# A change to a kernel

A Trainium2 kernel in raw Bass. Each change is traced through the code before it is run; then its result is given, and at the end why.

## The inputs

From the reference program:

~~~python
kernel_name = 'mk_adaln_d1_jaxref_r8_4ab6e0'
~~~

The reference program's inputs, by name, type and shape:

~~~text
L0_attn_x: float32 [4, 512, 128]
L0_attn_WQ: float32 [128, 128]
L0_attn_WK: float32 [128, 128]
L0_attn_WV: float32 [128, 128]
L0_attn_WO: float32 [128, 128]
L0_ffn_wf: float32 [128, 128]
L0_ffn_uf: float32 [128, 128]
L0_ffn_bf: float32 [128]
L0_ffn_wi: float32 [128, 128]
L0_ffn_ui: float32 [128, 128]
L0_ffn_bi: float32 [128]
L0_ffn_wc: float32 [128, 128]
L0_ffn_uc: float32 [128, 128]
L0_ffn_bc: float32 [128]
L0_ffn_wo: float32 [128, 128]
L0_ffn_uo: float32 [128, 128]
L0_ffn_bo: float32 [128]
L0_ffn_in_c: float32 [128]
L0_c: float32 [4, 128]
L0_wmod: float32 [128, 768]
~~~

## The kernel

This version passes the check below.

~~~python
from contextlib import ExitStack
import concourse.bass as bass
from concourse import mybir
F32 = mybir.dt.float32
BF16 = mybir.dt.bfloat16
ALU = mybir.AluOpType
ACT = mybir.ActivationFunctionType
AX_X = mybir.AxisListType.X
P = 128
B, S, D = 4, 512, 128
H = 16
DK = D // H
NT = S // P
HG = 4
GB = H // HG
G = B * GB
NBANK = 10
SCALE = float(DK) ** -0.5
EPS = 1e-5
MASKED = -3.0e38
TWO_ONES = 1.001937866210938
Q_PART = (0, 0, 0, 1, 1, 2)
K_PART = (0, 1, 2, 0, 1, 0)
MAX_ROW = DK * len(Q_PART)
CW = 32
EXP_LAG, PV_LAG = 18, 30
def work_order():
    work = [(-60, "crow", 0), (-54, "silu", 0), (-48, "mod", 0), (-46, "wide", 0), (-35, "ga", 0), (-34, "mod2", 0),
            (-33, "floor", 0)]
    work += [(1, "bias", 0), (3, "w_in", 0), (6, "w_state", 0)]
    for b in range(B):
        t = GB * NBANK * b
        if b == 0:
            work += [(-58 + i, "stat1", i) for i in range(NT)] + [(-52 + i, "apply1", i) for i in range(NT)]
            work += [(-55, "aggr1", b), (-45, "lnT1", b), (-40, "q", b), (-39, "mid_q", b), (-38, "k", b)]
            work += [(-37, "mid_k", b), (-37, "stack", b), (-36, "v", b)]
        elif b == 1:
            work += [(-44, "stat1", NT + i) for i in range(NT)] + [(-30, "apply1", NT + i) for i in range(NT)]
            work += [(-43, "aggr1", b), (-29, "lnT1", b), (-20, "q", b), (-19, "mid_q", b), (-18, "k", b)]
            work += [(-17, "mid_k", b), (-17, "stack", b), (-16, "v", b)]
        else:
            e = t - 54
            work += [(e + i, "stat1", NT * b + i) for i in range(NT)] + [(e + 11 + i, "apply1", NT * b + i) for i in range(NT)]
            work += [(e + 4, "aggr1", b), (e + 17, "lnT1", b), (e + 20, "q", b), (e + 21, "mid_q", b), (e + 23, "k", b)]
            work += [(e + 24, "mid_k", b), (t - 22, "stack", b), (t - 13, "v", b)]
        work += [(t + 75 + i, "stat2", NT * b + i) for i in range(NT)] + [(t + 83 + i, "apply2", NT * b + i) for i in range(NT)]
        work += [(t + 71, "attnT", b), (t + 74, "wo", b), (t + 79, "aggr2", b)]
        if b < B - 1:
            work += [(t + 88, "lnT2", b), (t + 92, "gate_f", b), (t + 94, "forget", b), (t + 97, "gate_i", b)]
            work += [(t + 103, "gate_c", b), (t + 105, "state", b)]
    for g in range(G):
        t = NBANK * g
        work += [(t + 10, "max_parts", g), (t + 13, "maxT", g)]
        work += [(t + PV_LAG + 8, "out_copy", g), (t + PV_LAG + 10, "outT", g)]
    return sorted(work, key=lambda w: w[0])
WORK = work_order()
STEPS = range(WORK[0][0], WORK[-1][0] + 1)
SHARED = ("crow", "mod", "mod2", "bias", "w_in", "w_state", "ga", "lnT1", "q", "k", "v", "maxT", "outT", "attnT", "wo", "lnT2",
          "gate_f", "gate_i", "gate_c")
LAST_SHARED = [("lnT2", B - 1), ("last_h", B - 1), ("last_y", B - 1)]
SHARED_AT = {w: n for n, w in enumerate([w[1:] for w in WORK if w[1] in SHARED] + LAST_SHARED)}
NORMS = [(w[1][-1], w[2]) for w in WORK if w[1] in ("aggr1", "aggr2")]
def work_at(t):
    return [w[1:] for w in WORK if w[0] == t]
def attention_at(t, lag):
    g, k = divmod(t - lag, NBANK)
    return (g, k) if 0 <= g < G else None
def exp_bank(k):
    pair, j = divmod(k, NBANK // 2)
    a, b = 2 * pair, 2 * pair + 1
    return ([(a, 0, 0, 512)], [(b, 0, 0, 512)], [(a, 1, 0, 384), (a, 3, 384, 128)],
            [(b, 1, 0, 384), (b, 3, 384, 128)], [(a, 2, 0, 256), (b, 2, 256, 256)])[j]
def max_bank(k):
    pair, j = divmod(k, NBANK // 2)
    a, b = 2 * pair, 2 * pair + 1
    return ([(a, 3, 0, 512)], [(b, 3, 0, 512)], [(a, 2, 0, 384), (a, 0, 384, 128)],
            [(b, 2, 0, 384), (b, 0, 384, 128)], [(a, 1, 0, 256), (b, 1, 256, 256)])[j]
def strip(h, j):
    return next((k, c0) for k in range(NBANK) for hh, jj, c0, _ in exp_bank(k) if (hh, jj) == (h, j))
def adaln_block(nc, x, WQ, WK, WV, WO, wf, uf, bf, wi, ui, bi, wc, uc, bc, wo, uo, bo, in_c, c, wmod, out):
    ctx = ExitStack()
    with ctx:
        def sb(name, shape, dt=F32):
            return ctx.enter_context(nc.sbuf_tensor(name, shape, dt))
        def sem(name):
            return ctx.enter_context(nc.semaphore(name))
        parts_dram = nc.dram_tensor("parts", [B, 2, 3, DK, H, S], BF16, kind="Internal")
        x_sb = sb("x_sb", [P, B, NT, D])
        x2_sb = sb("x2_sb", [P, B, NT, D])
        w_qkv = sb("w_qkv", [P, 3, D])
        wo_sb = sb("wo_sb", [P, D])
        wo_gated = sb("wo_gated", [P, B, D])
        ffn_w = sb("ffn_w", [P, 8, D])
        ffn_wT = sb("ffn_wT", [P, 8, D])
        wmod_sb = sb("wmod_sb", [P, 6 * D])
        c_rows = sb("c_rows", [B, D])
        c_cols = sb("c_cols", [P, B])
        bias_rows = sb("bias_rows", [5, D])
        bias_cols = sb("bias_cols", [P, 5])
        half_bias = sb("half_bias", [P, 2])
        silu_sb = sb("silu_sb", [P, 3, B])
        silu_wide = sb("silu_wide", [P, B, P])
        mod = sb("mod", [P, 6, B])
        gb_sb = sb("gb_sb", [P, 3, B])
        ga_sb = sb("ga_sb", [P, 3, B * D])
        ident = sb("ident", [P, P])
        ident_b = sb("ident_b", [P, P], BF16)
        mask = sb("mask", [P, S], BF16)
        m_half = sb("m_half", [P, NT])
        two_ones = sb("two_ones", [P, 1])
        stats = sb("stats", [P, 2, NT, 6])
        meanvar = sb("meanvar", [P, 2, NT, 2])
        rstd = sb("rstd", [P, 2, 2, NT])
        z_sb = sb("z_sb", [P, 2, NT, D])
        hT = sb("hT", [P, S])
        h2T = sb("h2T", [P, B, S])
        rem = sb("rem", [P, 2, S])
        parts = sb("parts_sb", [P, 2, 3, S], BF16)
        Qst = sb("Qst", [P, 2, H, S], BF16)
        Kst = sb("Kst", [P, 2, H, S], BF16)
        Vst = sb("Vst", [P, 2, NT, H, CW])
        negm = sb("negm", [P, 2, HG, NT])
        mrest = sb("mrest", [P, HG * NT])
        mparts = sb("mparts", [P, 2, 3, HG * NT], BF16)
        mrow = sb("mrow", [3 * HG * NT, 2, P], BF16)
        Pr = sb("Pr", [P, 2, NBANK, 512])
        oT = sb("oT", [P, 2, S])
        recip = sb("recip", [P, NT * HG])
        attn = sb("attn", [P, NT, D])
        attnT = sb("attnT", [P, S])
        gates = sb("gates", [P, 3, S])
        state2 = sb("state2", [P, S])
        fc, ig = ga_sb[:, 1], ga_sb[:, 2]
        h_out, hg = Pr[:, 0, 0:B], Pr[:, 0, B:2 * B]
        y_sb = Pr[:, 1, 0:B].rearrange("p b (i d) -> p b i d", i=NT)
        def bank(name):
            return ctx.enter_context(nc.psum_tensor(name, [P, 512], F32))
        ps_max = [bank(f"ps_max{n}") for n in range(3)]
        ps_exp = [bank(f"ps_exp{n}") for n in range(2)]
        ps_out = bank("ps_out")
        ps_shared = [bank(f"ps_shared{n}") for n in range(2)]
        ps_gate = ps_max
        ps_h = [ps_exp[0], ps_exp[1], ps_out, ps_shared[SHARED_AT["last_h", B - 1] % 2]]
        ps_y = [*ps_max, ps_shared[SHARED_AT["last_y", B - 1] % 2]]
        x_in = [sem(f"x_in{b}") for b in range(B)]
        c_in, bias_in, wmod_in, w_in, ffnw_in, wo_in = (sem(n) for n in ("c_in", "bias_in", "wmod_in", "w_in", "ffnw_in", "wo_in"))
        ident_made, consts_made, qst_clear, kst_set, v_ones = (sem(n) for n in ("ident_made", "consts_made", "qst_clear", "kst_set", "v_ones"))
        shared_filled = sem("shared_filled")
        shared_drained = [sem("shared_drained0"), sem("shared_drained1")]
        max_filled, max_drained = sem("max_filled"), sem("max_drained")
        exp_filled, exp_drained = sem("exp_filled"), sem("exp_drained")
        masked = sem("masked")
        out_filled, out_drained = sem("out_filled"), sem("out_drained")
        max_split, mrow_stored = sem("max_split"), [sem("mrow_in0"), sem("mrow_in1")]
        parts_hi, parts_mid, parts_lo = sem("parts_hi"), sem("parts_mid"), sem("parts_lo")
        parts_out = [[sem(f"parts_out_{o}{p}") for p in range(3)] for o in "qk"]
        stack_in = [sem("stack_in0"), sem("stack_in1")]
        first_heads_in = sem("first_heads_in")
        ln_tile, ln_stats, ln_rstd, ln_z = (sem(n) for n in ("ln_tile", "ln_stats", "ln_rstd", "ln_z"))
        silu_tanh, silu_ready, gate_copied = sem("silu_tanh"), sem("silu_ready"), sem("gate_copied")
        wo_ready, wide_ready = sem("wo_ready"), sem("wide_ready")
        state_ready, forget_ready = sem("state_ready"), sem("forget_ready")
        gate_filled, gate_ready = sem("gate_filled"), sem("gate_ready")
        pair_made, small_made = sem("pair_made"), sem("small_made")
        h_filled, h_ready, hg_ready, y_filled, y_ready, y_out = (sem(n) for n in ("h_filled", "h_ready", "hg_ready", "y_filled", "y_ready", "y_out"))
        dve_step, pool_step, act_step = sem("dve_step"), sem("pool_step"), sem("act_step")
        def wait_filled(eng, kind, n):
            eng.wait_ge(shared_filled, SHARED_AT[kind, n] + 1)
        def shared_bank(kind, n):
            return ps_shared[SHARED_AT[kind, n] % 2]
        def drained_by(kind, n):
            return shared_drained[SHARED_AT[kind, n] % 2]
        def wait_drained(eng, kind, n):
            eng.wait_ge(drained_by(kind, n), SHARED_AT[kind, n] // 2 + 1)
        def stacks_loaded(b):
            return 16 * (6 * (b // 2 + 1) + b // 2)
        RUNS = [(0, 3), (3, 2), (5, 1)]
        def stacks_ready(eng, g):
            b = g // GB
            if g == 0:
                eng.wait_ge(first_heads_in, 16 * 6)
            else:
                eng.wait_ge(stack_in[b % 2], stacks_loaded(b))
        block = ctx.enter_context(nc.Block())
        @block.sync
        def _(sp):
            def store_part(b, op, part):
                sp.wait_ge((parts_hi, parts_mid, parts_lo)[part], 2 * b + op + 1)
                sp.dma_start(parts_dram[b, op, part].rearrange("d h s -> h d s"), parts[:, op, part]).then_inc(parts_out[op][part], 16)
            def load_run(b, op, run, h0, h1, done):
                t, many = RUNS[run]
                rows, part = slice(DK * t, DK * (t + many)), run if op == 0 else many - 1
                sp.wait_ge(parts_out[op][part], 16 * (b + 1))
                if op == 0:
                    src = parts_dram[b, 0, run, :, h0:h1].rearrange("d h s -> d (h s)").unsqueeze(0).broadcast_to([many, DK, (h1 - h0) * S])
                else:
                    src = parts_dram[b, 1, 0:many, :, h0:h1].rearrange("t d h s -> (t d) (h s)")
                sp.dma_start((Qst, Kst)[op][rows, b % 2, h0:h1], src).then_inc(done, 16)
            sp.dma_start(x_sb[:, 0], x[0].rearrange("(i p) d -> p i d", p=P)).then_inc(x_in[0], 16)
            for n, w in enumerate((WQ, WK, WV)):
                sp.dma_start(w_qkv[:, n], w[:, :]).then_inc(w_in, 16)
            sp.dma_start(x_sb[:, 1], x[1].rearrange("(i p) d -> p i d", p=P)).then_inc(x_in[1], 16)
            sp.dma_start(wo_sb[:], WO[:, :]).then_inc(wo_in, 16)
            for n, v in enumerate((bf, bi, bc, bo, in_c)):
                sp.dma_start(bias_rows[n:n + 1, :], v.rearrange("(a n) -> a n", a=1)).then_inc(bias_in, 16)
            for i, w in enumerate((wf, wi, wc, wo, uf, ui, uc, uo)):
                sp.dma_start(ffn_w[:, i], w[:, :]).then_inc(ffnw_in, 16)
            for t in STEPS:
                for kind, n in work_at(t):
                    if kind == "stack":
                        for part in range(3):
                            store_part(n, 0, part)
                        if n == 1:
                            for b in range(2, B):
                                sp.dma_start(x_sb[:, b], x[b].rearrange("(i p) d -> p i d", p=P)).then_inc(x_in[b], 16)
                        store_part(n, 1, 0)
                        if n < 2:
                            sp.wait_ge(qst_clear, n + 1)
                            sp.wait_ge(kst_set, n + 1)
                        else:
                            sp.wait_ge(exp_filled, NBANK * GB * (n - 1))
                            sp.dma_start(Qst[MAX_ROW:MAX_ROW + 3, n % 2], Qst[96:99, n % 2]).then_inc(stack_in[n % 2], 16)
                        first, done = (HG, first_heads_in) if n == 0 else (H, stack_in[n % 2])
                        load_run(n, 0, 0, 0, first, done)
                        store_part(n, 1, 1)
                        load_run(n, 0, 1, 0, first, done)
                        store_part(n, 1, 2)
                        load_run(n, 0, 2, 0, first, done)
                        for run in (2, 1, 0):
                            load_run(n, 1, run, 0, first, done)
                        if n == 0:
                            for op, run in ((0, 0), (0, 1), (0, 2), (1, 2), (1, 1), (1, 0)):
                                load_run(n, op, run, first, H, stack_in[0])
                    elif kind == "maxT":
                        wait_drained(sp, "maxT", n)
                        if n >= 2:
                            sp.wait_ge(mrow_stored[n % 2], 16 * (n // 2))
                        b, h = n // GB, HG * (n % GB)
                        sp.dma_start(Qst[MAX_ROW:MAX_ROW + 3, b % 2, h:h + HG, :], mrow[:, n % 2]).then_inc(mrow_stored[n % 2], 16)
            for b in range(B):
                sp.wait_ge(y_ready, b + 1)
                sp.dma_start(out[b].rearrange("(i p) d -> p i d", p=P), y_sb[:, b]).then_inc(y_out, 16)
            sp.wait_ge(y_out, 16 * B)
        @block.gpsimd
        def _(pool):
            steps = [0]
            def link(ins):
                steps[0] += 1
                ins.then_inc(pool_step, 1)
                pool.wait_ge(pool_step, steps[0])
            nc.gpsimd.memset(two_ones[:], TWO_ONES).then_inc(pair_made, 1)
            link(nc.gpsimd.memset(ident[:], 0.0))
            nc.gpsimd.affine_select(out=ident[:], in_=ident[:], compare_op=ALU.not_equal, fill=1.0, base=0,
                                    pattern=[[-1, P]], channel_multiplier=1).then_inc(ident_made, 1)
            nc.gpsimd.memset(Qst[:, 0].rearrange("p h s -> p (h s)").bitcast(F32), 0.0).then_inc(qst_clear, 1)
            nc.gpsimd.memset(m_half[:], -0.5).then_inc(small_made, 1)
            pool.wait_ge(small_made, 1)
            for t in STEPS:
                for kind, n in work_at(t):
                    if kind in ("aggr1", "aggr2"):
                        m = NORMS.index((kind[-1], n))
                        pool.wait_ge(ln_stats, m + 1)
                        link(nc.gpsimd.tensor_scalar(rstd[:, m % 2, 0], meanvar[:, m % 2, :, 1], EPS, None, ALU.add))
                        nc.gpsimd.tensor_tensor(out=rstd[:, m % 2, 1], in0=rstd[:, m % 2, 0], in1=m_half[:],
                                                op=ALU.pow).then_inc(ln_rstd, 1)
                        if (kind, n) == ("aggr1", 0):
                            link(nc.gpsimd.memset(mask[:], 0.0))
                            nc.gpsimd.tensor_copy(ident_b[:], ident[:])
                            nc.gpsimd.affine_select(out=mask[:], in_=mask[:], compare_op=ALU.is_ge, fill=MASKED, base=S - P,
                                                    pattern=[[-1, S]], channel_multiplier=1).then_inc(consts_made, 1)
                        elif (kind, n) == ("aggr1", 1):
                            link(nc.gpsimd.memset(Vst[:], 0.0))
                            nc.gpsimd.memset(Vst[:, :, :, :, DK:DK + 1], 1.0).then_inc(v_ones, 1)
                            nc.gpsimd.memset(Qst[:, 1].rearrange("p h s -> p (h s)").bitcast(F32), 0.0).then_inc(qst_clear, 1)
                    elif kind in ("mid_q", "mid_k") and n:
                        op = "qk".index(kind[-1])
                        pool.wait_ge(parts_mid, 2 * n + op + 1)
                        nc.gpsimd.tensor_tensor(out=parts[:, op, 2], in0=rem[:, op], in1=parts[:, op, 1],
                                                op=ALU.subtract).then_inc(parts_lo, 1)
                    elif kind == "max_parts":
                        pool.wait_ge(max_drained, NBANK * (n + 1))
                        if n >= 2:
                            wait_filled(pool, "maxT", n - 2)
                        if n:
                            pool.wait_ge(max_split, n)
                        m, mp = negm[:, n % 2].rearrange("p h i -> p (h i)"), mparts[:, n % 2]
                        link(nc.gpsimd.tensor_copy(mp[:, 0], m))
                        link(nc.gpsimd.tensor_tensor(out=mrest[:], in0=m, in1=mp[:, 0], op=ALU.subtract))
                        link(nc.gpsimd.tensor_copy(mp[:, 1], mrest[:]))
                        nc.gpsimd.tensor_tensor(out=mp[:, 2], in0=mrest[:], in1=mp[:, 1], op=ALU.subtract).then_inc(max_split, 1)
                at = attention_at(t, EXP_LAG)
                if at and at[1] % 5 == 4:
                    g, k = at
                    pool.wait_ge(exp_drained, NBANK * g + k + 1)
                    first = Pr[:, g % 2, k - 4:k]
                    for blocks in (first[:, :, 0:P], first[:, 2:4, 384:512],
                                   Pr[:, g % 2, k].rearrange("p (h q) -> p h q", h=2)[:, :, 0:P]):
                        last = nc.gpsimd.affine_select(out=blocks, in_=blocks, compare_op=ALU.is_ge, fill=0.0, base=0,
                                                       pattern=[[0, blocks.shape[1]], [1, P]], channel_multiplier=-1)
                    last.then_inc(masked, 1)
        @block.scalar
        def _(act):
            def tanh_gate(out_, src, i):
                return nc.scalar.activation(out_, src, ACT.Tanh, scale=0.5 if i < 2 else 1.0,
                                            bias=half_bias[:, i:i + 1] if i < 2 else bias_cols[:, 2:3])
            act.dma_start(c_rows[:], c[:, :]).then_inc(c_in, 16)
            act.dma_start(wmod_sb[:], wmod[:, :]).then_inc(wmod_in, 16)
            nc.scalar.preload_act_table(ACT.Exp)
            def set_key_rows(b):
                act.wait_ge(pair_made, 1)
                nc.scalar.activation(Kst[:, b].rearrange("p h s -> p (h s)").bitcast(F32),
                                     two_ones[:, 0:1].broadcast_to([P, H * S // 2]), ACT.Copy).then_inc(kst_set, 1)
            for t in STEPS:
                for kind, n in work_at(t):
                    if kind == "out_copy":
                        act.wait_ge(out_filled, n + 1)
                        if n >= 2:
                            wait_filled(act, "outT", n - 2)
                        nc.scalar.activation(oT[:, n % 2], ps_out[:], ACT.Copy).then_inc(out_drained, 1)
                    if kind not in SHARED or kind in ("mod", "mod2", "ga", "outT", "wo"):
                        continue
                    src, done = shared_bank(kind, n), drained_by(kind, n)
                    wait_filled(act, kind, n)
                    if kind == "crow":
                        nc.scalar.activation(c_cols[:], src[:, 0:B], ACT.Copy).then_inc(done, 1)
                        wait_drained(act, kind, n)
                        nc.scalar.activation(silu_sb[:, 0], c_cols[:], ACT.Tanh, scale=0.5).then_inc(silu_tanh, 1)
                        set_key_rows(0)
                    elif kind == "bias":
                        nc.scalar.activation(bias_cols[:], src[:, 0:5], ACT.Copy).then_inc(done, 1)
                        wait_drained(act, kind, n)
                        nc.scalar.activation(half_bias[:], bias_cols[:, 0:2], ACT.Copy, scale=0.5).then_inc(act_step, 1)
                    elif kind == "w_in":
                        nc.scalar.activation(ffn_wT[:, 0:4].rearrange("p n m -> p (n m)"), src[:], ACT.Copy).then_inc(done, 1)
                    elif kind == "w_state":
                        nc.scalar.activation(ffn_wT[:, 4:8].rearrange("p n m -> p (n m)"), src[:], ACT.Copy, scale=0.5).then_inc(done, 1)
                    elif kind == "lnT1":
                        wait_drained(act, "mod", 0)
                        if n:
                            wait_filled(act, "v", n - 1)
                        nc.scalar.activation(hT[:], src[:], ACT.Identity, scale=mod[:, 1, n:n + 1],
                                             bias=mod[:, 0, n:n + 1]).then_inc(done, 1)
                    elif kind in ("q", "k"):
                        op = "qk".index(kind)
                        if n:
                            act.wait_ge(parts_out[op][0], 16 * n)
                        nc.scalar.activation(parts[:, op, 0], src[:], ACT.Copy).then_inc(parts_hi, 1)
                        if (kind, n) == ("k", 0):
                            set_key_rows(1)
                    elif kind == "v":
                        act.wait_ge(v_ones, 1)
                        if n >= 2:
                            act.wait_ge(out_filled, GB * (n - 1))
                        nc.scalar.activation(Vst[:, n % 2, :, :, 0:DK], src[:].rearrange("p (i h d) -> p i h d", i=NT, d=DK),
                                             ACT.Copy).then_inc(done, 1)
                    elif kind == "maxT":
                        if n >= 2:
                            act.wait_ge(mrow_stored[n % 2], 16 * (n // 2))
                        nc.scalar.activation(mrow[:, n % 2], src[0:3 * HG * NT, 0:P // 2].bitcast(BF16), ACT.Copy).then_inc(done, 1)
                    elif kind == "attnT":
                        if n:
                            wait_filled(act, "wo", n - 1)
                        nc.scalar.activation(attnT[:], src[:], ACT.Copy).then_inc(done, 1)
                    elif kind == "lnT2":
                        wait_drained(act, "mod2", 0)
                        nc.scalar.activation(h2T[:, n], src[:], ACT.Identity, scale=mod[:, 4, n:n + 1],
                                             bias=mod[:, 3, n:n + 1]).then_inc(done, 1)
                    else:
                        i = "fic".index(kind[-1])
                        if (kind, n) == ("gate_f", 0):
                            act.wait_ge(act_step, 1)
                        act.wait_ge(state_ready, n + 2)
                        tanh_gate(gates[:, i], src[:], i).then_inc(done, 1)
                at = attention_at(t, EXP_LAG)
                if at:
                    g, k = at
                    if k == 0 and g >= 2:
                        act.wait_ge(out_filled, g - 1)
                    act.wait_ge(exp_filled, NBANK * g + k + 1)
                    nc.scalar.activation(Pr[:, g % 2, k], ps_exp[(NBANK * g + k) % 2][:], ACT.Exp, scale=SCALE).then_inc(exp_drained, 1)
            n = B - 1
            wait_filled(act, "lnT2", n)
            nc.scalar.activation(h2T[:, n], shared_bank("lnT2", n)[:], ACT.Identity, scale=mod[:, 4, n:n + 1],
                                 bias=mod[:, 3, n:n + 1]).then_inc(drained_by("lnT2", n), 1)
            act.wait_ge(state_ready, B + 1)
            for i in range(3):
                act.wait_ge(gate_filled, i + 1)
                tanh_gate(gates[:, i], ps_gate[i][:], i).then_inc(gate_ready, 1)
            for t in range(B):
                act.wait_ge(h_filled, t + 1)
                nc.scalar.activation(h_out[:, t], ps_h[t][:], ACT.Tanh, bias=bias_cols[:, 3:4]).then_inc(h_ready, 1)
        @block.vector
        def _(dve):
            steps = [0]
            def link(ins):
                steps[0] += 1
                ins.then_inc(dve_step, 1)
                dve.wait_ge(dve_step, steps[0])
            def signed_floor(out_, gate, sign, magnitude):
                link(nc.vector.tensor_scalar(sign, gate, 0.0, 2.0, ALU.is_ge, ALU.mult))
                link(nc.vector.scalar_tensor_tensor(out=magnitude, in0=gate, scalar=-1.0, in1=gate, op0=ALU.mult, op1=ALU.max))
                link(nc.vector.tensor_scalar(magnitude, magnitude, 0.25, None, ALU.max))
                link(nc.vector.scalar_tensor_tensor(out=out_, in0=sign, scalar=1.0, in1=magnitude, op0=ALU.subtract, op1=ALU.mult))
            def times_forget():
                nc.vector.scalar_tensor_tensor(out=fc[:], in0=gates[:, 0], scalar=1.0, in1=state2[:],
                                               op0=ALU.add, op1=ALU.mult).then_inc(forget_ready, 1)
            def new_state(n):
                link(nc.vector.scalar_tensor_tensor(out=ig[:], in0=gates[:, 1], scalar=1.0, in1=gates[:, 2], op0=ALU.add, op1=ALU.mult))
                dve.wait_ge(forget_ready, n + 1)
                nc.vector.scalar_tensor_tensor(out=state2[:], in0=fc[:], scalar=0.5, in1=ig[:], op0=ALU.mult,
                                               op1=ALU.add).then_inc(state_ready, 1)
            for t in STEPS:
                for kind, n in work_at(t):
                    if kind in ("mod", "mod2", "ga", "wo", "outT"):
                        wait_filled(dve, kind, n)
                        src, done = shared_bank(kind, n), drained_by(kind, n)
                    if kind == "silu":
                        dve.wait_ge(silu_tanh, 1)
                        link(nc.vector.scalar_tensor_tensor(out=silu_sb[:, 1], in0=silu_sb[:, 0], scalar=1.0, in1=c_cols[:],
                                                            op0=ALU.add, op1=ALU.mult))
                        nc.vector.tensor_scalar(silu_sb[:, 2], silu_sb[:, 1], 0.5, None, ALU.mult).then_inc(silu_ready, 1)
                    elif kind in ("mod", "mod2"):
                        m = 0 if kind == "mod" else 3
                        nc.vector.tensor_scalar(mod[:, m + 1], src[:, (m + 1) * B:(m + 2) * B], 1.0, None, ALU.add)
                        if kind == "mod2":
                            nc.vector.tensor_copy(mod[:, 5], src[:, 5 * B:6 * B]).then_inc(gate_copied, 1)
                        nc.vector.tensor_copy(mod[:, m], src[:, m * B:(m + 1) * B]).then_inc(done, 1)
                        if kind == "mod2":
                            dve.wait_ge(gate_copied, 1)
                            signed_floor(gb_sb[:, 2], mod[:, 5], gb_sb[:, 0], gb_sb[:, 1])
                    elif kind == "wide":
                        dve.wait_ge(silu_ready, 1)
                        for b in range(B):
                            last = nc.vector.tensor_copy(silu_wide[:, b], silu_sb[:, 2, b:b + 1].broadcast_to([P, P]))
                        last.then_inc(wide_ready, 1)
                        nc.vector.memset(state2[:], 0.0).then_inc(state_ready, 1)
                    elif kind == "bias":
                        dve.wait_ge(state_ready, 1)
                        wait_drained(dve, kind, n)
                        nc.vector.tensor_scalar(state2[:], state2[:], bias_cols[:, 4:5], 2.0, ALU.add, ALU.mult).then_inc(state_ready, 1)
                    elif kind == "ga":
                        nc.vector.tensor_copy(ga_sb[:, 0], src[:]).then_inc(done, 1)
                    elif kind == "floor":
                        wait_drained(dve, "ga", n)
                        signed_floor(ga_sb[:, 0], ga_sb[:, 0], ga_sb[:, 1], ga_sb[:, 2])
                        dve.wait_ge(wo_in, 16)
                        for b in range(B):
                            last = nc.vector.tensor_tensor(out=wo_gated[:, b], in0=wo_sb[:], in1=ga_sb[:, 0, b * D:(b + 1) * D], op=ALU.mult)
                        last.then_inc(wo_ready, 1)
                    elif kind in ("stat1", "stat2"):
                        b, i = divmod(n, NT)
                        m = NORMS.index((kind[-1], b))
                        if i == 0 and kind == "stat1":
                            dve.wait_ge(x_in[b], 16)
                        if i == 0 and kind == "stat2":
                            wait_drained(dve, "wo", b)
                        if i == 0 and m >= 2:
                            dve.wait_ge(ln_rstd, m - 1)
                        src = x_sb if kind == "stat1" else x2_sb
                        nc.vector.bn_stats(stats[:, m % 2, i], src[:, b, i]).then_inc(ln_tile, 1)
                    elif kind in ("aggr1", "aggr2"):
                        m = NORMS.index((kind[-1], n))
                        dve.wait_ge(ln_tile, NT * (m + 1))
                        for i in range(NT):
                            last = nc.vector.bn_aggr(meanvar[:, m % 2, i], stats[:, m % 2, i])
                        last.then_inc(ln_stats, 1)
                    elif kind in ("apply1", "apply2"):
                        b, i = divmod(n, NT)
                        m = NORMS.index((kind[-1], b))
                        src = x_sb if kind == "apply1" else x2_sb
                        if i == 0:
                            dve.wait_ge(ln_rstd, m + 1)
                            if m >= 2:
                                wait_filled(dve, "lnT" + NORMS[m - 2][0], NORMS[m - 2][1])
                        nc.vector.tensor_scalar(z_sb[:, m % 2, i], src[:, b, i], meanvar[:, m % 2, i, 0:1],
                                                rstd[:, m % 2, 1, i:i + 1], ALU.subtract, ALU.mult).then_inc(ln_z, 1)
                    elif kind in ("q", "k"):
                        op = "qk".index(kind)
                        dve.wait_ge(parts_hi, 2 * n + op + 1)
                        if n:
                            dve.wait_ge(parts_lo, 2 * n)
                        nc.vector.tensor_tensor(out=rem[:, op], in0=shared_bank(kind, n)[:], in1=parts[:, op, 0],
                                                op=ALU.subtract).then_inc(drained_by(kind, n), 1)
                    elif kind in ("mid_q", "mid_k"):
                        op = "qk".index(kind[-1])
                        wait_drained(dve, kind[-1], n)
                        if n:
                            dve.wait_ge(parts_out[op][1], 16 * n)
                            dve.wait_ge(parts_out[op][2], 16 * n)
                        nc.vector.tensor_copy(parts[:, op, 1], rem[:, op]).then_inc(parts_mid, 1)
                        if n == 0:
                            dve.wait_ge(parts_mid, op + 1)
                            nc.vector.tensor_tensor(out=parts[:, op, 2], in0=rem[:, op], in1=parts[:, op, 1],
                                                    op=ALU.subtract).then_inc(parts_lo, 1)
                    elif kind == "outT":
                        prod = src[:].rearrange("p (i c v) -> p i c v", i=NT, v=CW)
                        if n and n % GB == 0:
                            wait_filled(dve, "attnT", n // GB - 1)
                        if n:
                            wait_drained(dve, "outT", n - 1)
                        r = recip[:].rearrange("p (i c) -> p i c", i=NT)
                        link(nc.vector.reciprocal(r, prod[:, :, :, DK]))
                        h = HG * DK * (n % GB)
                        nc.vector.tensor_tensor(out=attn[:, :, h:h + HG * DK].rearrange("p i (c v) -> p i c v", v=DK),
                                                in0=prod[:, :, :, 0:DK], in1=r.unsqueeze(3).broadcast_to([P, NT, HG, DK]),
                                                op=ALU.mult).then_inc(done, 1)
                    elif kind == "wo":
                        nc.vector.tensor_tensor(out=x2_sb[:, n].rearrange("p i d -> p (i d)"), in0=src[:],
                                                in1=x_sb[:, n].rearrange("p i d -> p (i d)"), op=ALU.add).then_inc(done, 1)
                    elif kind == "forget":
                        dve.wait_ge(state_ready, n + 2)
                        wait_drained(dve, "gate_f", n)
                        times_forget()
                    elif kind == "state":
                        wait_drained(dve, "gate_i", n)
                        wait_drained(dve, "gate_c", n)
                        new_state(n)
                at = attention_at(t, 0)
                if at:
                    g, k = at
                    if k == 0 and g == 0:
                        dve.wait_ge(consts_made, 1)
                    if k == 0 and g >= 2:
                        dve.wait_ge(max_split, g - 1)
                    dve.wait_ge(max_filled, NBANK * g + k + 1)
                    pb = ps_max[(NBANK * g + k) % 3]
                    m = negm[:, g % 2]
                    for h, i, c0, w in max_bank(k):
                        last = nc.vector.tensor_tensor_reduce(
                            out=pb[:, c0:c0 + w], in0=pb[:, c0:c0 + w], in1=mask[:, S - w:S], scale=-1.0, scalar=-MASKED,
                            op0=ALU.add, op1=ALU.min, accum_out=m[:, h, i:i + 1])
                    last.then_inc(max_drained, 1)
            dve.wait_ge(state_ready, B + 1)
            dve.wait_ge(gate_ready, 1)
            times_forget()
            dve.wait_ge(gate_ready, 3)
            new_state(B - 1)
            for t in range(B + 1):
                if t < B:
                    dve.wait_ge(h_ready, t + 1)
                    nc.vector.tensor_scalar(hg[:, t], h_out[:, t], gb_sb[:, 2, t:t + 1], None, ALU.mult).then_inc(hg_ready, 1)
                if t:
                    dve.wait_ge(y_filled, t)
                    nc.vector.tensor_tensor(out=y_sb[:, t - 1].rearrange("p i d -> p (i d)"), in0=ps_y[t - 1][:],
                                            in1=x2_sb[:, t - 1].rearrange("p i d -> p (i d)"), op=ALU.add).then_inc(y_ready, 1)
        @block.tensor
        def _(pe):
            def fills(ins):
                ins.then_inc(shared_filled, 1)
            def take_shared(kind, n):
                at = SHARED_AT[kind, n]
                if at >= 2:
                    pe.wait_ge(shared_drained[at % 2], at // 2)
                return shared_bank(kind, n)
            def transpose_norm(which, n):
                m = NORMS.index((which, n))
                pb = take_shared("lnT" + which, n)
                for i in range(NT):
                    pe.wait_ge(ln_z, NT * m + i + 1)
                    last = nc.tensor.transpose(pb[:, P * i:P * (i + 1)], z_sb[:, m % 2, i], ident[:])
                fills(last)
            for t in STEPS:
                at = attention_at(t, 0)
                if at:
                    g, k = at
                    b, h0 = g // GB, HG * (g % GB)
                    if k == 0:
                        stacks_ready(pe, g)
                    n = NBANK * g + k
                    if n >= 3:
                        pe.wait_ge(max_drained, n - 2)
                    pb = ps_max[n % 3]
                    for h, i, c0, w in max_bank(k):
                        last = nc.tensor.matmul(pb[:, c0:c0 + w], Qst[:, b % 2, h0 + h, P * i:P * (i + 1)], Kst[:, b % 2, h0 + h, 0:w],
                                                start=True, stop=True)
                    last.then_inc(max_filled, 1)
                for kind, n in work_at(t):
                    if kind not in SHARED:
                        continue
                    if kind in ("lnT1", "lnT2"):
                        transpose_norm(kind[-1], n)
                        continue
                    pb = take_shared(kind, n)
                    if kind == "crow":
                        pe.wait_ge(ident_made, 1)
                        pe.wait_ge(c_in, 16)
                        fills(nc.tensor.transpose(pb[:, 0:B], c_rows[:, :], ident[0:B, 0:B]))
                    elif kind == "bias":
                        pe.wait_ge(bias_in, 16 * 5)
                        fills(nc.tensor.transpose(pb[:, 0:5], bias_rows[:, :], ident[0:5, 0:5]))
                    elif kind in ("w_in", "w_state"):
                        pe.wait_ge(ffnw_in, 16 * 8)
                        for i in range(4):
                            last = nc.tensor.transpose(pb[:, P * i:P * (i + 1)], ffn_w[:, 4 * (kind == "w_state") + i], ident[:])
                        fills(last)
                    elif kind in ("mod", "mod2"):
                        pe.wait_ge(silu_ready, 1)
                        pe.wait_ge(wmod_in, 16)
                        for m in (0, 1) if kind == "mod" else (3, 4, 5):
                            last = nc.tensor.matmul(pb[:, m * B:(m + 1) * B], wmod_sb[:, m * D:(m + 1) * D], silu_sb[:, 2], start=True, stop=True)
                        fills(last)
                    elif kind == "ga":
                        pe.wait_ge(wide_ready, 1)
                        for b in range(B):
                            last = nc.tensor.matmul(pb[:, b * D:(b + 1) * D], silu_wide[:, b], wmod_sb[:, 2 * D:3 * D], start=True, stop=True)
                        fills(last)
                    elif kind in ("q", "k"):
                        wait_drained(pe, "lnT1", n)
                        pe.wait_ge(w_in, 16 * 3)
                        fills(nc.tensor.matmul(pb[:], w_qkv[:, "qk".index(kind)], hT[:], start=True, stop=True))
                    elif kind == "v":
                        for i in range(NT):
                            last = nc.tensor.matmul(pb[:, P * i:P * (i + 1)], hT[:, P * i:P * (i + 1)], w_qkv[:, 2], start=True, stop=True)
                        fills(last)
                    elif kind == "maxT":
                        pe.wait_ge(max_split, n + 1)
                        fills(nc.tensor.transpose(pb[0:3 * HG * NT, 0:P // 2].bitcast(BF16),
                                                  mparts[:, n % 2].rearrange("p t m -> p (t m)"), ident_b[:]))
                    elif kind == "outT":
                        pe.wait_ge(out_drained, n + 1)
                        for i in range(NT):
                            last = nc.tensor.transpose(pb[:, P * i:P * (i + 1)], oT[:, n % 2, P * i:P * (i + 1)], ident[:])
                        fills(last)
                    elif kind == "attnT":
                        wait_drained(pe, "outT", GB * n + GB - 1)
                        for i in range(NT):
                            last = nc.tensor.transpose(pb[:, P * i:P * (i + 1)], attn[:, i], ident[:])
                        fills(last)
                    elif kind == "wo":
                        wait_drained(pe, "attnT", n)
                        pe.wait_ge(wo_ready, 1)
                        for i in range(NT):
                            last = nc.tensor.matmul(pb[:, P * i:P * (i + 1)], attnT[:, P * i:P * (i + 1)], wo_gated[:, n], start=True, stop=True)
                        fills(last)
                    else:
                        i = "fic".index(kind[-1])
                        pe.wait_ge(state_ready, n + 2)
                        if (kind, n) == ("gate_f", 0):
                            wait_drained(pe, "w_in", 0)
                            wait_drained(pe, "w_state", 0)
                        nc.tensor.matmul(pb[:], ffn_wT[:, 4 + i], state2[:], start=True, stop=False)
                        wait_drained(pe, "lnT2", n)
                        fills(nc.tensor.matmul(pb[:], ffn_wT[:, i], h2T[:, n], start=False, stop=True))
                at = attention_at(t, EXP_LAG)
                if at:
                    g, k = at
                    b, h0 = g // GB, HG * (g % GB)
                    if k == 0:
                        pe.wait_ge(mrow_stored[g % 2], 16 * (g // 2 + 1))
                    n = NBANK * g + k
                    if n >= 2:
                        pe.wait_ge(exp_drained, n - 1)
                    for h, j, c0, w in exp_bank(k):
                        last = nc.tensor.matmul(ps_exp[n % 2][:, c0:c0 + w], Kst[:, b % 2, h0 + h, P * j:P * (j + 1)],
                                                Qst[:, b % 2, h0 + h, P * j:S], start=True, stop=True)
                    last.then_inc(exp_filled, 1)
                at = attention_at(t, PV_LAG)
                if at and at[1] in (0, 2, 4, 6):
                    g, j = at[0], at[1] // 2
                    b, h0 = g // GB, HG * (g % GB)
                    if j == 0:
                        pe.wait_ge(masked, 2 * (g + 1))
                        wait_drained(pe, "v", b)
                        if g:
                            pe.wait_ge(out_drained, g)
                    for h in range(HG):
                        bk, c0 = strip(h, j)
                        last = nc.tensor.matmul(ps_out[CW * h:CW * (h + 1), P * j:S], Vst[:, b % 2, j, h0 + h],
                                                Pr[:, g % 2, bk, c0:c0 + S - P * j], start=j == 0, stop=j == NT - 1)
                    if j == NT - 1:
                        last.then_inc(out_filled, 1)
            pe.wait_ge(max_drained, NBANK * G)
            pe.wait_ge(state_ready, B + 1)
            for i in range(3):
                nc.tensor.matmul(ps_gate[i][:], ffn_wT[:, 4 + i], state2[:], start=True, stop=False)
            pe.wait_ge(exp_drained, NBANK * G)
            pe.wait_ge(out_drained, G)
            for t in range(B - 1):
                nc.tensor.matmul(ps_h[t][:], ffn_wT[:, 3], h2T[:, t], start=True, stop=False)
            transpose_norm("2", B - 1)
            wait_drained(pe, "lnT2", B - 1)
            for i in range(3):
                nc.tensor.matmul(ps_gate[i][:], ffn_wT[:, i], h2T[:, B - 1], start=False, stop=True).then_inc(gate_filled, 1)
            take_shared("last_h", B - 1)
            nc.tensor.matmul(ps_h[B - 1][:], ffn_wT[:, 3], h2T[:, B - 1], start=True, stop=False)
            pe.wait_ge(state_ready, B + 2)
            for t in range(B):
                nc.tensor.matmul(ps_h[t][:], ffn_wT[:, 7], state2[:], start=False, stop=True).then_inc(h_filled, 1)
            for t in range(B):
                pe.wait_ge(hg_ready, t + 1)
                for i in range(NT):
                    last = nc.tensor.transpose(ps_y[t][:, P * i:P * (i + 1)], hg[:, t, P * i:P * (i + 1)], ident[:])
                last.then_inc(y_filled, 1)
_INS = ["L0_attn_x", "L0_attn_WQ", "L0_attn_WK", "L0_attn_WV", "L0_attn_WO", "L0_ffn_wf", "L0_ffn_uf", "L0_ffn_bf",
        "L0_ffn_wi", "L0_ffn_ui", "L0_ffn_bi", "L0_ffn_wc", "L0_ffn_uc", "L0_ffn_bc", "L0_ffn_wo", "L0_ffn_uo",
        "L0_ffn_bo", "L0_ffn_in_c", "L0_c", "L0_wmod"]
def kernel(**inputs):
    import numpy as np
    import concourse.bacc as bacc
    from concourse.bass_utils import run_bass_kernel_spmd
    nc = bacc.Bacc("TRN2", target_bir_lowering=False, num_devices=1)
    arrays, args = {}, []
    for name in _INS:
        a = np.ascontiguousarray(inputs[name])
        arrays[f"in_{name}"] = a
        args.append(nc.dram_tensor(f"in_{name}", a.shape, mybir.dt.from_np(a.dtype), kind="ExternalInput").ap())
    out = nc.dram_tensor("out", (B, S, D), F32, kind="ExternalOutput").ap()
    adaln_block(nc, *args, out)
    r = run_bass_kernel_spmd(nc, [arrays], core_ids=[0])
    return r.results[0]["out"]
~~~

## The check

Each version is built for the chip and then run in the instruction-level simulator with its race detector on. The run must end, and the outputs must be finite and agree with the reference within bounds. A version can fail by a data race, a semaphore race, a deadlock, NaN or inf, wrong values, a read of memory that it has not written, or a refusal by the build. The simulator fills memory that was never written with NaN and refuses most reads of bytes that still belong to an earlier tile.

## Change 1, to the kernel above

~~~diff
--- before.py
+++ after.py
@@ -25,19 +25,18 @@
 CW = 32
 EXP_LAG, PV_LAG = 18, 30
 def work_order():
-    work = [(-60, "crow", 0), (-54, "silu", 0), (-48, "mod", 0), (-46, "wide", 0), (-35, "ga", 0), (-34, "mod2", 0),
-            (-33, "floor", 0)]
-    work += [(1, "bias", 0), (3, "w_in", 0), (6, "w_state", 0)]
+    work = [(-60, "crow", 0), (-54, "silu", 0), (-48, "mod", 0), (3, "w_in", 0), (6, "w_state", 0), (11, "bias", 0)]
+    work += [(40, "wide", 0), (41, "ga", 0), (43, "mod2", 0), (46, "floor", 0)]
     for b in range(B):
         t = GB * NBANK * b
         if b == 0:
             work += [(-58 + i, "stat1", i) for i in range(NT)] + [(-52 + i, "apply1", i) for i in range(NT)]
             work += [(-55, "aggr1", b), (-45, "lnT1", b), (-40, "q", b), (-39, "mid_q", b), (-38, "k", b)]
-            work += [(-37, "mid_k", b), (-37, "stack", b), (-36, "v", b)]
+            work += [(-37, "mid_k", b), (-37, "stack", b), (8, "v", b)]
         elif b == 1:
-            work += [(-44, "stat1", NT + i) for i in range(NT)] + [(-30, "apply1", NT + i) for i in range(NT)]
-            work += [(-43, "aggr1", b), (-29, "lnT1", b), (-20, "q", b), (-19, "mid_q", b), (-18, "k", b)]
-            work += [(-17, "mid_k", b), (-17, "stack", b), (-16, "v", b)]
+            work += [(-47, "stat1", NT + i) for i in range(NT)] + [(-41, "apply1", NT + i) for i in range(NT)]
+            work += [(-46, "aggr1", b), (-29, "lnT1", b), (-20, "q", b), (-19, "mid_q", b), (-18, "k", b)]
+            work += [(-17, "mid_k", b), (-17, "stack", b), (14, "v", b)]
         else:
             e = t - 54
             work += [(e + i, "stat1", NT * b + i) for i in range(NT)] + [(e + 11 + i, "apply1", NT * b + i) for i in range(NT)]
@@ -112,7 +111,7 @@
         meanvar = sb("meanvar", [P, 2, NT, 2])
         rstd = sb("rstd", [P, 2, 2, NT])
         z_sb = sb("z_sb", [P, 2, NT, D])
-        hT = sb("hT", [P, S])
+        hT = sb("hT", [P, 2, S])
         h2T = sb("h2T", [P, B, S])
         rem = sb("rem", [P, 2, S])
         parts = sb("parts_sb", [P, 2, 3, S], BF16)
@@ -269,10 +268,11 @@
                             nc.gpsimd.affine_select(out=mask[:], in_=mask[:], compare_op=ALU.is_ge, fill=MASKED, base=S - P,
                                                     pattern=[[-1, S]], channel_multiplier=1).then_inc(consts_made, 1)
                         elif (kind, n) == ("aggr1", 1):
+                            nc.gpsimd.memset(Qst[:, 1].rearrange("p h s -> p (h s)").bitcast(F32), 0.0).then_inc(qst_clear, 1)
+                            nc.gpsimd.memset(Kst[:, 1].rearrange("p h s -> p (h s)").bitcast(F32), TWO_ONES).then_inc(kst_set, 1)
                             link(nc.gpsimd.memset(Vst[:], 0.0))
                             nc.gpsimd.memset(Vst[:, :, :, :, DK:DK + 1], 1.0).then_inc(v_ones, 1)
-                            nc.gpsimd.memset(Qst[:, 1].rearrange("p h s -> p (h s)").bitcast(F32), 0.0).then_inc(qst_clear, 1)
-                    elif kind in ("mid_q", "mid_k") and n:
+                    elif kind in ("mid_q", "mid_k") and n >= 2:
                         op = "qk".index(kind[-1])
                         pool.wait_ge(parts_mid, 2 * n + op + 1)
                         nc.gpsimd.tensor_tensor(out=parts[:, op, 2], in0=rem[:, op], in1=parts[:, op, 1],
@@ -306,10 +306,6 @@
             act.dma_start(c_rows[:], c[:, :]).then_inc(c_in, 16)
             act.dma_start(wmod_sb[:], wmod[:, :]).then_inc(wmod_in, 16)
             nc.scalar.preload_act_table(ACT.Exp)
-            def set_key_rows(b):
-                act.wait_ge(pair_made, 1)
-                nc.scalar.activation(Kst[:, b].rearrange("p h s -> p (h s)").bitcast(F32),
-                                     two_ones[:, 0:1].broadcast_to([P, H * S // 2]), ACT.Copy).then_inc(kst_set, 1)
             for t in STEPS:
                 for kind, n in work_at(t):
                     if kind == "out_copy":
@@ -325,7 +321,9 @@
                         nc.scalar.activation(c_cols[:], src[:, 0:B], ACT.Copy).then_inc(done, 1)
                         wait_drained(act, kind, n)
                         nc.scalar.activation(silu_sb[:, 0], c_cols[:], ACT.Tanh, scale=0.5).then_inc(silu_tanh, 1)
-                        set_key_rows(0)
+                        act.wait_ge(pair_made, 1)
+                        nc.scalar.activation(Kst[:, 0].rearrange("p h s -> p (h s)").bitcast(F32),
+                                             two_ones[:, 0:1].broadcast_to([P, H * S // 2]), ACT.Copy).then_inc(kst_set, 1)
                     elif kind == "bias":
                         nc.scalar.activation(bias_cols[:], src[:, 0:5], ACT.Copy).then_inc(done, 1)
                         wait_drained(act, kind, n)
@@ -336,17 +334,15 @@
                         nc.scalar.activation(ffn_wT[:, 4:8].rearrange("p n m -> p (n m)"), src[:], ACT.Copy, scale=0.5).then_inc(done, 1)
                     elif kind == "lnT1":
                         wait_drained(act, "mod", 0)
-                        if n:
-                            wait_filled(act, "v", n - 1)
-                        nc.scalar.activation(hT[:], src[:], ACT.Identity, scale=mod[:, 1, n:n + 1],
+                        if n >= 2:
+                            wait_filled(act, "v", n - 2)
+                        nc.scalar.activation(hT[:, n % 2], src[:], ACT.Identity, scale=mod[:, 1, n:n + 1],
                                              bias=mod[:, 0, n:n + 1]).then_inc(done, 1)
                     elif kind in ("q", "k"):
                         op = "qk".index(kind)
                         if n:
                             act.wait_ge(parts_out[op][0], 16 * n)
                         nc.scalar.activation(parts[:, op, 0], src[:], ACT.Copy).then_inc(parts_hi, 1)
-                        if (kind, n) == ("k", 0):
-                            set_key_rows(1)
                     elif kind == "v":
                         act.wait_ge(v_ones, 1)
                         if n >= 2:
@@ -433,8 +429,8 @@
                         for b in range(B):
                             last = nc.vector.tensor_copy(silu_wide[:, b], silu_sb[:, 2, b:b + 1].broadcast_to([P, P]))
                         last.then_inc(wide_ready, 1)
+                    elif kind == "bias":
                         nc.vector.memset(state2[:], 0.0).then_inc(state_ready, 1)
-                    elif kind == "bias":
                         dve.wait_ge(state_ready, 1)
                         wait_drained(dve, kind, n)
                         nc.vector.tensor_scalar(state2[:], state2[:], bias_cols[:, 4:5], 2.0, ALU.add, ALU.mult).then_inc(state_ready, 1)
@@ -488,8 +484,8 @@
                             dve.wait_ge(parts_out[op][1], 16 * n)
                             dve.wait_ge(parts_out[op][2], 16 * n)
                         nc.vector.tensor_copy(parts[:, op, 1], rem[:, op]).then_inc(parts_mid, 1)
-                        if n == 0:
-                            dve.wait_ge(parts_mid, op + 1)
+                        if n < 2:
+                            dve.wait_ge(parts_mid, 2 * n + op + 1)
                             nc.vector.tensor_tensor(out=parts[:, op, 2], in0=rem[:, op], in1=parts[:, op, 1],
                                                     op=ALU.subtract).then_inc(parts_lo, 1)
                     elif kind == "outT":
@@ -607,10 +603,10 @@
                     elif kind in ("q", "k"):
                         wait_drained(pe, "lnT1", n)
                         pe.wait_ge(w_in, 16 * 3)
-                        fills(nc.tensor.matmul(pb[:], w_qkv[:, "qk".index(kind)], hT[:], start=True, stop=True))
+                        fills(nc.tensor.matmul(pb[:], w_qkv[:, "qk".index(kind)], hT[:, n % 2], start=True, stop=True))
                     elif kind == "v":
                         for i in range(NT):
-                            last = nc.tensor.matmul(pb[:, P * i:P * (i + 1)], hT[:, P * i:P * (i + 1)], w_qkv[:, 2], start=True, stop=True)
+                            last = nc.tensor.matmul(pb[:, P * i:P * (i + 1)], hT[:, n % 2, P * i:P * (i + 1)], w_qkv[:, 2], start=True, stop=True)
                         fills(last)
                     elif kind == "maxT":
                         pe.wait_ge(max_split, n + 1)
~~~

### Trace

1. Hunks in order.
- Schedule: `bias` moves to 11, `wide`, `ga`, `mod2` and `floor` to 40, 41, 43 and 46, `v` 0 and 1 to 8 and 14. The b=1 stat, aggr and apply steps move to -47, -46 and -41. `SHARED_AT` changes, so bank parities change.
- `hT` becomes `[P, 2, S]`.
- Pool `aggr1` 1: the Qst[1] memset moves first, and a new Kst[1] memset increments `kst_set`. Pool's mid work starts at n >= 2.
- ACT: `set_key_rows` is removed; Kst[0] is written inline at `crow`; Kst[1] is no longer written here.
- ACT `lnT1`: waits on v n-2 and writes `hT[:, n % 2]`.
- DVE: the `state2` memset moves from `wide` to `bias`; `mid` n=1 makes part 2 on DVE.
- PE: q, k and v read `hT[:, n % 2]`.

2. Does the b=1 statistic order block DVE? `(-47, "stat1", NT + i)` has no `+ i`, so all four come at -47, before `dve.wait_ge(ln_tile, 8)` at -46. The applies at -41 need `ln_rstd` >= 2 from Pool, which needs only `ln_stats` 2. `NORMS` order is unchanged, and m=1 uses slot 1 of z, stats and rstd, first used here. No block.

3. Space grows by 2048 bytes, with a total near the limit.
- x_sb to wmod_sb: 31744.
- c_rows to silu_wide: 3164, giving 34908.
- mod, gb, ga: 6288, giving 41196.
- ident to two_ones: 1812, giving 43008.
- stats, meanvar, rstd: 320, giving 43328.
- z 4096, hT 4096, h2T 8192, rem 4096, parts 6144, giving 69952.
- Qst and Kst 65536, Vst 16384, giving 151872.
- negm to mrow: 896, giving 152768.
- Pr 40960, oT 4096, recip 64, attn and attnT 4096, gates 6144, state2 2048, giving 210176.
The usable space is about 208 KiB (the Trainium skill's SBUF page), so about 2,600 bytes remain, and padding of the small tensors fits.

4. Can hT be overwritten early? Slot 0 is written by lnT1 0, read by q, k at -40, -38 and v 0 at step 8. lnT1 2 is at 43 and has `wait_filled(act, "v", 0)`. PE runs matmuls in order, so v 0 filled also covers q 0 and k 0. lnT1 1 writes slot 1, untouched before. lnT1 3 at 83 waits on v 1, issued at 14. v itself has no wait on `lnT1`, but q of the same n did `wait_drained(pe, "lnT1", n)` earlier on PE. All b values are covered.

5. Shared banks and the moved work. Around 43 the PE order is outT 0 (40), ga (41), mod2, lnT1 2, maxT 3. mod2 waits for outT 0 drained by DVE at 40; lnT1 2 waits for ga drained at DVE 41; maxT 3 waits for mod2 drained at DVE 43, whose work precedes DVE's attention part. PE's ga needs `wide_ready` from DVE 40. DVE's outT 0 needs ACT's out_copy at 38, fed by PE's PV at 36. At 6 to 14: w_state, v0, bias, maxT0, v1, each waiting two fills back; `v_ones` comes from Pool's early work. No cycle appears.

6. Late consumers: `wo_ready` is set at 46 against wo at 74; mod2 at 43 against lnT2 at 88; fc and ig scratch is used by floor at 46 against forget at 94. PV first needs v 0 at step 30 and v 1 at 70. These hold by waits as well as steps.

7. state2: `memset ... state_ready` gives 1, `wait_ge(state_ready, 1)`, then tensor_scalar gives 2. gate_f 0 waits for 2. The counts B+1 and B+2 at the tail are unchanged.

8. parts_lo for n=1: DVE waits `parts_mid` >= 2n+op+1, that is 3 and 4, after its own copy, then subtracts. Before that it waited for `parts_out[op][2]` >= 16, so the old part 2 was stored. parts_lo reaches 4 on DVE; Pool's n=2 increment follows `parts_mid` 5, and DVE's q 2 waited for 4. Each increment is ordered.

9. Kst[1] values and operands: a Pool memset of SBUF through an F32 view with TWO_ONES is legal and carries two bf16 ones per word, as `two_ones` did. SP's b=1 loads wait for `kst_set` >= 2, the sum of both writers, so Kst[1] is set before its DMA.

10. What of the value 1? `kst_set` now has two producers: ACT (`Kst[:, 0]` ... `.then_inc(kst_set, 1)`) and Pool (`Kst[:, 1]` ... `.then_inc(kst_set, 1)`). SP at n=0 has `sp.wait_ge(kst_set, n + 1)`, a wait for 1. Is ACT's increment ordered before Pool's? Pool waits `ln_stats` >= 2. DVE makes that at -46, after silu (`silu_tanh`), mod (filled by PE after `silu_ready` and `wmod_in`), and `x_in[1]`. ACT issues the Kst[0] write after the `silu_tanh` increment, so none of these waits covers it. Pool can add the first 1 while ACT is still writing. The two increments are unordered, and either can meet the wait.

11. Does something else protect the data? SP first ran `store_part(0, 0, 0)`, waiting `parts_hi` >= 1. That comes from ACT's q 0 copy, later on ACT's FIFO than the Kst[0] write. So the Kst[0] load is probably ordered behind the write, and wrong bytes are unlikely. That path does not order Pool's increment with ACT's, nor with SP's wait for 1. Before the change both increments came from ACT in queue order. `qst_clear` still has Pool alone, so its value 1 is unambiguous.

12. Weighing: values, space and progress hold. The one fault is `kst_set`, raised by two engines with no order between them while SP waits for 1. A race detector on semaphores should meet it early, at the first stack. The remaining doubt is whether the order through `parts_hi` satisfies it. The forecast is a semaphore race.

Verdict before the run: it fails with a semaphore race (chance of passing: 27 in 100).

### Result

The version passed the check.

## Why change 1 passed

A near version deadlocked:

~~~text
DeadlockException: Deadlock detected!
simulate(): machine quiescent with 40 timeline(s) still parked — deadlock:
  core 0 I-1250: parked on SemWait { wait: SyncWait { sync_type: semaphore, id: 149, ant_name: Some("state_ready"), wait_mode: sem_ge_imm, wait_value: Some(1), wait_reg: None }, receive_overhead_ns: 11 }
  core 0 I-140: parked on SemWait { wait: SyncWait { sync_type: semaphore, id: 116, ant_name: Some("shared_drained0"), wait_mode: sem_ge_imm, wait_value: Some(8), wait_reg: None }, receive_overhead_ns: 0 }
[cut]
~~~

From that version to this one:

~~~diff
--- before.py
+++ after.py
@@ -430,6 +430,6 @@
                             last = nc.vector.tensor_copy(silu_wide[:, b], silu_sb[:, 2, b:b + 1].broadcast_to([P, P]))
                         last.then_inc(wide_ready, 1)
+                    elif kind == "bias":
                         nc.vector.memset(state2[:], 0.0).then_inc(state_ready, 1)
-                    elif kind == "bias":
                         dve.wait_ge(state_ready, 1)
                         wait_drained(dve, kind, n)
~~~

Moving `bias` to 11 and `wide` to 40 reverses their order on DVE. The `bias` branch runs `dve.wait_ge(state_ready, 1)`, and the first `state_ready` increment is on the `state2` memset. In the near version that memset stood in the `wide` branch, later on the same queue, so DVE waited for its own later instruction. The message shows I-1250 parked on `state_ready` >= 1. The wait on `shared_drained0` >= 8 is likely a follower: `maxT` 1 is shared fill 14, and its drain depends on DVE's max reductions through Pool and PE. Here `nc.vector.memset(state2[:], 0.0).then_inc(state_ready, 1)` follows `elif kind == "bias":`, directly before the wait. The rule comes from the code: a wait must not precede its only producer on one in-order queue.

The two producers of `kst_set` are also safe. Before its wait for 1, SP runs `store_part(n, 1, 0)`, which waits for `parts_hi` >= 2. ACT raises that after the Kst[0] write, and the Trainium skill calls ScalarE's queue strict FIFO. ACT's own increment has therefore arrived, and Pool's cannot stand in for it. For b = 1 the wait is for 2, both increments. `hT` slot 0 is held by `wait_filled(act, "v", n - 2)`.

On a chip. No chip run of this version is shown, and a pass in the simulator leaves that open.

The trace in hindsight. Step 10 went wrong: "The two increments are unordered, and either can meet the wait." The first half is true, but Pool's increment alone cannot carry SP past the wait. The step assumed that unordered producers alone make a race. Step 11 had found the ordering through `parts_hi` but kept the fault, because that path orders Pool's increment neither with ACT's nor with "SP's wait for 1". That is true but does not matter: the path orders ACT's increment before SP's wait, since `parts_hi` comes from ACT after `kst_set` and SP waits for it first. The stronger line is `store_part(n, 1, 0)`, which needs `parts_hi` >= 2, while step 11 cited only 1. Whether Pool's increment comes early or late then changes nothing.

Step 7 reached the memset and counted 1 then 2, but did not ask why it had to move, nor compare `bias` at 11 with `wide` at 40. That comparison shows the riskiest place of the change. The byte sum of 210176 recounts correctly and leaves about 2,600 bytes, and the other steps stand.

To carry over. When a schedule table reorders work on one engine, check that each first increment still precedes the waits on it in that engine's queue. When a semaphore gains a second producer, check whether the waiter has already waited for something the needed producer raises later.
